# A change to a kernel

A Trainium2 kernel in raw Bass. Each change is traced through the code before it is run; then its result is given, and at the end why.

## The inputs

From the reference program:

~~~python
kernel_name = 'mk_xattn_ffn_d1_seqx_r4_7b0150'
~~~

The reference program's inputs, by name, type and shape:

~~~text
x: float32 [8, 256, 256]
ctx_1024: float32 [8, 256, 256]
mask_BxS2_bf1: bool [8, 256]
mask_BxSxS2_bf1: bool [8, 256, 256]
L0_xattn_Wq: float32 [256, 256]
L0_xattn_Wk: float32 [256, 256]
L0_xattn_Wv: float32 [256, 256]
L0_xattn_Wo: float32 [256, 256]
L0_xattn_bo: float32 [256]
L0_ffn_w_gate: float32 [8, 256]
L0_ffn_W1: float32 [8, 256, 1024]
L0_ffn_b1: float32 [8, 1024]
L0_ffn_W2: float32 [8, 1024, 256]
L0_ffn_b2: float32 [8, 256]
~~~

## The kernel

This version passes the check below. Parts that the changes do not touch are left out, as marked.

~~~python
from contextlib import ExitStack
import numpy as np
import concourse.bass as bass
from concourse import mybir
F32 = mybir.dt.float32
F32R = mybir.dt.float32r
BF16 = mybir.dt.bfloat16
U8 = mybir.dt.uint8
I32 = mybir.dt.int32
I16 = mybir.dt.int16
ALU = mybir.AluOpType
ACT = mybir.ActivationFunctionType
AX = mybir.AxisListType
P = 128
LN_EPS = 1e-5
BIG = 2.0 ** 100
FAR = 2.0 ** 17
class Step:
    def __init__(self, ctx, nc, name, by=1):
        self.sem, self.by, self.count, self.waited = ctx.enter_context(nc.semaphore(name)), by, 0, {}
    def did(self, instruction):
        instruction.then_inc(self.sem, self.by)
        self.count += self.by
def need(engine, step, count=None):
    count = step.count if count is None else count
    if count > step.waited.get(engine, 0):
        engine.wait_ge(step.sem, count)
        step.waited[engine] = count
class Queue:
    def __init__(self, engine):
        self.engine, self.kept = engine, []
    def _keep(self, call, args, kwargs):
        entry = Entry(call, args, kwargs)
        self.kept.append(entry)
        return entry
    def matmul(self, *args, **kwargs):
        return self._keep(self.engine.matmul, args, kwargs)
    def transpose(self, *args, **kwargs):
        return self._keep(self.engine.transpose, args, kwargs)
    def wait_ge(self, *args):
        return self._keep(self.engine.wait_ge, args, {})
    def write(self, masked):
        for entry in self.kept:
            kwargs = dict(entry.kwargs)
            unmasked = kwargs.pop("unmasked", {})
            if not masked:
                if unmasked is None:
                    continue
                kwargs.update(unmasked)
            instruction = entry.call(*entry.args, **kwargs)
            for sem, by in entry.raised:
                instruction.then_inc(sem, by)
class Entry:
    def __init__(self, call, args, kwargs):
        self.call, self.args, self.kwargs, self.raised = call, args, kwargs, []
    def then_inc(self, sem, by):
        self.raised.append((sem, by))
def build(nc, x, ctxT, pad, pad_c_in, mask, maskT, WqT_in, WkT_in, WvT_in, WoT_in, bo, wgT_in, W1, b1T_in, W2, b2, out):
    pe, dve, act, pool, sp = nc.tensor, nc.vector, nc.scalar, nc.gpsimd, nc.sync
    NB, L, E = x.shape
    NE, _, F = W1.shape
    D = 16
    H = E // D
    TT = L // P
    KC = E // P
    NT = NB * TT
    HALF = 4 * D
    MQ = H * HALF // P
    MF = F // P
    OQ = 4
    OS = P // OQ
    SCALE = 1.0 / float(np.sqrt(D))
    TS = 256
    TOP = 2
    REGION = NT * P + TS
    EXTRA = (TOP * NT * P - NE) // TS
    NTILE = NE + EXTRA
    MORE = NT * P // TS - 1
    assert TT == 2 and KC == 2 and H == 16 and MQ == 8
    x_d = x.rearrange("n (t p) e -> n p t e", p=P)
    c_d = ctxT.rearrange("n (k p) l -> n p k l", p=P)
    m_d = mask.rearrange("n (t p) k -> n p t k", p=P)
    mT_d = maskT.rearrange("n (t p) q -> n p t q", p=P)
    out_d = out.rearrange("n (t p) e -> p (n t) e", p=P)
    lists = nc.dram_tensor("lists", [NE * REGION, E], F32, kind="Internal").ap()
    results = nc.dram_tensor("results", [NTILE * TS, E], F32, kind="Internal").ap()
    top = ExitStack()
    with top:
        def step(name, by=1):
            return Step(top, nc, name, by)
        def sb(ctx, name, shape, dt=F32):
            return ctx.enter_context(nc.sbuf_tensor(name, shape, dt))
        ident = sb(top, "ident", [P, P])
        x2 = sb(top, "x2", [P, NT, E])
        b1T = sb(top, "b1T", [P, NE * MF])
        less = sb(top, "less", [P, NE, NE])
        base = sb(top, "base", [P, NE])
        place = sb(top, "place", [P, NT, NE])
        chosen = sb(top, "chosen", [P, NT, NE], BF16)
        weight = sb(top, "weight", [P, NT, NE])
        run = sb(top, "run", [P, NE], BF16)
        onesb = sb(top, "onesb", [P, P], BF16)
        zero = sb(top, "zero", [P, TS // P, E])
        w1_in = [sb(top, "w1_in0", [P, KC, F])]
        w2_in = [sb(top, "w2_in0", [P, MF, E])]
        A = ExitStack()
        bank = [A.enter_context(nc.psum_tensor(f"bank{i}", [P, 512], F32)) for i in range(8)]
        s1_bank, s2_bank, pv_bank = bank[0:2], bank[2:4], bank[4]
        MISC = (5, 6, 7)
        WqT = [sb(A, f"WqT{i}", [P, KC, E], F32R) for i in range(2)]
        WkT = [sb(A, f"WkT{i}", [P, KC, E], F32R) for i in range(2)]
        WvT = [sb(A, f"WvT{i}", [P, KC, E], F32R) for i in range(2)]
        WoT = [sb(A, f"WoT{i}", [P, KC, E], F32R) for i in range(2)]
        WgT = sb(A, "WgT", [P, KC, NE])
        bo_b = sb(A, "bo_b", [P, E])
        padB = sb(A, "padB", [P, NT])
        padR = sb(A, "padR", [P, NB, L], BF16)
        identb = sb(A, "identb", [P, P], BF16)
        before = sb(A, "before", [P, P], BF16)
# ... lines 120 to 123 left out
        nbig = sb(A, "nbig", [P, 1])
        xin = [sb(A, f"xin{i}", [P, TT, E]) for i in range(2)]
        cin = [sb(A, f"cin{i}", [P, KC, L]) for i in range(2)]
        min_ = [sb(A, f"min{i}", [P, 2, TT, L], U8) for i in range(2)]
        stats = [sb(A, f"stats{i}", [P, TT, 6]) for i in range(2)]
        mv = [sb(A, f"mv{i}", [P, TT, 2]) for i in range(2)]
        ve = [sb(A, f"ve{i}", [P, TT]) for i in range(2)]
        rstd = [sb(A, f"rstd{i}", [P, TT]) for i in range(2)]
        free_ = sb(A, "free_", [P, TT])
        nanb = sb(A, "nanb", [P, NT])
        Bq = [sb(A, f"Bq{i}", [P, TT, L], BF16) for i in range(3)]
        Bk = [sb(A, f"Bk{i}", [P, TT, L], BF16) for i in range(3)]
        Q = [sb(A, f"Q{i}", [P, MQ, L], F32R) for i in range(3)]
        K = [sb(A, f"K{i}", [P, MQ, L], F32R) for i in range(3)]
        V = [sb(A, f"V{i}", [P, TT, H, OS]) for i in range(3)]
        any_mask = sb(A, "any_mask", [P, 1], I32)
        first = ExitStack()
        Wst = sb(first, "Wst", [P, 4, KC, E])
        pad_c = sb(first, "pad_c", [P, NT], U8)
        pad_r = sb(first, "pad_r", [P, NB, L], U8)
        masks_in = sb(first, "masks_in", [P, NB * L * L // P], U8)
        least = sb(first, "least", [P, 2])
        open_ = sb(first, "open_", [P, 1], BF16)
        rows16 = sb(first, "rows16", [P, D])
        rowsm = sb(first, "rowsm", [P, 1])
        ld_w = step("ld_w", 16)
        ld_x = [step(f"ld_x{i}", 16) for i in range(2)]
        ld_c = [step(f"ld_c{i}", 16) for i in range(2)]
        ld_m = [step(f"ld_m{i}", 16) for i in range(2)]
        ld_w1 = [step(f"ld_w1{i}", 16) for i in range(2)]
        ld_w2 = [step(f"ld_w2{i}", 16) for i in range(2)]
        st_list = [step(f"st_list{i}", 16) for i in range(2)]
        st_zero = step("st_zero", 16)
        ld_masks = step("ld_masks", 16)
        pe_flag, dve_flag = step("pe_flag"), step("dve_flag")
        pool_c = step("pool_c")
        dve_c = step("dve_c")
        pe_misc, act_misc, dve_misc = step("pe_misc"), step("act_misc"), step("dve_misc")
        act_bq, dve_bk, dve_lo = step("act_bq"), step("dve_bk"), step("dve_lo")
        pe_s1, dve_max = step("pe_s1"), step("dve_max")
        pe_s2, act_exp = step("pe_s2"), step("act_exp")
        pe_pv, dve_ot = step("pe_pv"), step("dve_ot")
        dve_ln, pool_ln, pool_x2 = step("dve_ln"), step("pool_ln"), step("pool_x2")
        dve_gate, act_gate = step("dve_gate"), step("act_gate")
        for i, w in enumerate((WkT_in, WqT_in, WvT_in, WoT_in)):
            ld_w.did(act.dma_start(Wst[:, i], w.rearrange("(k p) f -> p k f", p=P)))
        ld_w.did(act.dma_start(WgT[:], wgT_in.rearrange("(k p) e -> p k e", p=P)))
        ld_w.did(act.dma_start(b1T[:], b1T_in))
        ld_w.did(act.dma_start(bo_b[:], bo.rearrange("(o e) -> o e", o=1).to_broadcast([P, E])))
        ld_w.did(act.dma_start(pad_c[:], pad_c_in))
        ld_w.did(act.dma_start(pad_r[:].rearrange("p n l -> p (n l)"), pad.rearrange("(o n) l -> o (n l)", o=1)
                               .to_broadcast([P, NB * L])))
        made = {}
        def load(n):
            need(sp, dve_ln)
            need(sp, pool_ln)
            need(sp, pool_x2)
            need(sp, act_misc)
            need(sp, dve_lo)
            need(sp, act_bq)
            need(sp, dve_bk)
            ld_c[n % 2].did(sp.dma_start(cin[n % 2][:], c_d[n]))
            ld_x[n % 2].did(sp.dma_start(xin[n % 2][:], x_d[n]))
            ld_m[n % 2].did(sp.dma_start(min_[n % 2][:, 0], m_d[n]))
            ld_m[n % 2].did(sp.dma_start(min_[n % 2][:, 1], mT_d[n]))
        load(0)
        ld_masks.did(sp.dma_start(masks_in[:], mask.rearrange("n q k -> (n q k)").rearrange("(p f) -> p f", p=P)))
        load(1)
        pool_c.did(pool.memset(ident[:], 0.0))
        pool_c.did(pool.memset(half[:], -0.5))
        pool_c.did(pool.memset(nbig[:], -BIG))
        pool_c.did(pool.memset(less[:], 1.0))
        pool_c.did(pool.memset(before[:], 1.0))
        pool_c.did(pool.memset(onesb[:], 1.0))
        pool_c.did(pool.memset(run[:], 0.0))
        pool_c.did(pool.memset(zero[:], 0.0))
        for e in range(NE):
            pool_c.did(pool.memset(base[:, e:e + 1], float(e * REGION)))
        need(pool, pool_c)
        pool_c.did(pool.affine_select(out=ident[:], in_=ident[:], compare_op=ALU.not_equal, fill=1.0, base=0,
                                      pattern=[[-1, P]], channel_multiplier=1))
        pool_c.did(pool.affine_select(out=less[:], in_=less[:], compare_op=ALU.is_gt, fill=0.0, base=0,
                                      pattern=[[1, NE], [-1, NE]], channel_multiplier=0))
        pool_c.did(pool.affine_select(out=before[:], in_=before[:], compare_op=ALU.is_gt, fill=0.0, base=0,
                                      pattern=[[1, P]], channel_multiplier=-1))
        for i in range(3):
            pool_c.did(pool.memset(V[i][:, :, :, D:], 0.0))
        need(pool, pool_c)
        for i in range(3):
            pool_c.did(pool.memset(V[i][:, :, :, D:D + 1], 1.0))
        need(sp, pool_c)
        for e in range(NE):
            st_zero.did(sp.dma_start(lists[e * REGION:e * REGION + TS, :].rearrange("(t p) e -> p t e", p=P), zero[:]))
        ld_w1[0].did(sp.dma_start(w1_in[0][:], W1[0].rearrange("(k p) f -> p k f", p=P)))
        ld_w2[0].did(sp.dma_start(w2_in[0][:], W2[0].rearrange("(m p) d -> p m d", p=P)))
        need(dve, pool_c)
        i4 = ident[:].rearrange("p (a c d) -> p a c d", c=4, d=D)
        dve_c.did(dve.tensor_reduce(rows16[:], ident[:].rearrange("p (a h) -> p h a", h=D), AX.X, ALU.add))
        dve_c.did(dve.tensor_reduce(rowsm[:], i4[:, :, 0:2, :].rearrange("p a c d -> p a (c d)"), AX.XY, ALU.add))
        dve_c.did(dve.tensor_copy(identb[:], ident[:]))
        need(dve, dve_c)
        dve_c.did(dve.tensor_scalar(sel[:], rows16[:].rearrange("p (h o) -> p h o", o=1).to_broadcast([P, H, P]),
                                    rowsm[:], None, ALU.mult))
        features = ident[:].rearrange("p (s o d) -> p s o d", o=1, d=D).to_broadcast([P, P // D, 2, D])
        for part in range(2):
            for other in range(2):
                for rows_ in (pick_q[part][:, :, other::2, :], pick_k[part][:, :, 2 * other:2 * other + 2, :]):
                    dve_c.did(dve.tensor_scalar(rows_, features, float(part == other), None, ALU.mult))
        need(dve, ld_masks)
        need(dve, ld_w)
        dve_flag.did(dve.tensor_reduce(least[:, 0:1], masks_in[:].bitcast(I16), AX.X, ALU.min))
        dve_flag.did(dve.tensor_reduce(least[:, 1:2], pad_c[:], AX.X, ALU.min))
        need(dve, dve_flag)
        dve_flag.did(dve.scalar_tensor_tensor(open_[:], least[:, 0:1], 257.0, least[:, 1:2], ALU.is_ge, ALU.mult))
        need(pe, dve_flag)
        need(pe, pool_c)
        pe_flag.did(pe.matmul(bank[MISC[0]][:, 0:1], onesb[:], open_[:], start=True, stop=True))
        need(dve, pe_flag)
        dve_flag.did(dve.tensor_scalar(any_mask[:], bank[MISC[0]][:, 0:1], float(P), None, ALU.is_lt))
        need(pe, dve_flag)
        hidden_keys = pe.value_load(any_mask[0:1, 0:1], min_val=0, max_val=1)
        pe = Queue(nc.tensor)
        readers = {b: () for b in MISC}
        turns, given = list(MISC), []
        def take():
            if not turns:
                turns.append(given.pop(0))
            b = turns.pop(0)
            for stage, count in readers[b]:
                need(pe, stage, count)
            return b
        def claim():
            while not turns:
                yield
            return take()
        def give(b):
            readers[b] = ((act_misc, act_misc.count), (dve_misc, dve_misc.count))
            given.append(b)
        def parts(src, hi, lo):
            act_misc.did(act.activation(hi, src, ACT.Copy))
            need(dve, act_misc)
            dve_misc.did(dve.tensor_tensor(lo, src, hi.bitcast(F32), ALU.subtract))
        need(act, ld_w)
        need(dve, ld_w)
        need(pe, pool_c)
        need(pe, dve_c)
        for i, w in enumerate((WkT, WqT, WvT, WoT)):
            parts(Wst[:, i], w[0][:], w[1][:])
        need(pe, act_misc)
        need(pe, dve_misc)
        dve_misc.did(dve.tensor_scalar(padB[:], pad_c[:], BIG, None, ALU.mult))
        dve_misc.did(dve.tensor_scalar(padR[:], pad_r[:], BIG, -2.0 * BIG, ALU.mult, ALU.add))
        weights_done = dve_misc.count
        first.close()
        for engine in (act, dve, pool):
            need(engine, pe_misc)
            need(engine, dve_misc)
            need(engine, dve_c)
        xn = sb(A, "xn", [P, TT, E])
        xT = [sb(A, f"xT{i}", [P, KC, L], F32R) for i in range(2)]
        cT = [sb(A, f"cT{i}", [P, KC, L], F32R) for i in range(2)]
        flat = [[sb(A, f"flat{w}{i}", [P, KC, L], F32R) for i in range(2)] for w in range(2)]
        nmax = [sb(A, f"nmax{i}", [P, H, TT]) for i in range(2)]
        mrep = sb(A, "mrep", [P, TT, 2, 4, H])
        mT = [sb(A, f"mT{i}", [P, L], F32R) for i in range(2)]
        prob = [sb(A, f"prob{i}", [P, TT, L]) for i in range(3)]
        OT = [[sb(A, f"OT{i}{q}", [P, L]) for q in range(H // OQ)] for i in range(2)]
        rden = sb(A, "rden", [P, H])
        ao = sb(A, "ao", [P, TT, E])
        aT = [sb(A, f"aT{i}", [P, KC, L], F32R) for i in range(2)]
        x2n = [sb(A, f"x2n{i}", [P, TT, E]) for i in range(2)]
        yT = sb(A, "yT", [P, KC, L])
        lg = sb(A, "lg", [P, TT, NE])
        mx = sb(A, "mx", [P, TT])
        sm = sb(A, "sm", [P, TT])
        gate = sb(A, "gate", [P, TT, NE])
        larger = sb(A, "larger", [P, TT, NE, NE])
        equal = sb(A, "equal", [P, TT, NE, NE])
        rank = sb(A, "rank", [P, TT, NE])
        off = sb(A, "off", [P, TT, NE])
        ends = sb(A, "ends", [P, 2, TT])
        rows = [sb(A, f"rows{i}", [P, 2, TT], I32) for i in range(2)]
        pool_c.did(pool.memset(mrep[:], 0.0))
        def wait_made(tag):
            while tag not in made:
                yield
            for stage, count in made[tag]:
                need(pe, stage, count)
        read = {}
        def turn_rows(source, src, tag, dst):
            while source not in made:
                yield
            b = yield from claim()
            yield from wait_made(source)
            for kc in range(KC):
                for t in range(TT):
                    i = pe.transpose(bank[b][:, kc * L + t * P:kc * L + t * P + P], src[:, t, kc * P:(kc + 1) * P],
                                     ident[:])
            pe_misc.did(i)
            here = read[source] = pe_misc.count
            yield
            need(act, pe_misc, here)
            need(dve, pe_misc, here)
            v = bank[b][:].rearrange("p (k l) -> p k l", k=KC)
            if len(dst) == 2:
                parts(v, dst[0][:], dst[1][:])
            else:
                act_misc.did(act.activation(dst[0][:], v, ACT.Copy))
            give(b)
            here = ((act_misc, act_misc.count), (dve_misc, dve_misc.count))
            yield
            made[tag] = here
        def split_ctx(n):
            need(act, ld_c[n % 2])
            need(act, pe_misc, read.get(("c", n - 1), 0))
            act_misc.did(act.activation(cT[0][:], cin[n % 2][:], ACT.Copy))
            need(dve, ld_c[n % 2])
            need(dve, act_misc)
            dve_lo.did(dve.tensor_tensor(cT[1][:], cin[n % 2][:], cT[0][:].bitcast(F32), ALU.subtract))
            here = ((act_misc, act_misc.count), (dve_lo, dve_lo.count))
            yield
            made["c", n] = here
        def product(o, lhs, rhs):
            terms = [(lhs[a], rhs[c], kc) for kc in range(KC) for a, c in ((0, 0), (0, 1), (1, 0))]
            for j, (l, r, kc) in enumerate(terms):
                i = pe.matmul(o, l(kc), r(kc), start=(j == 0), stop=(j == len(terms) - 1))
            return i
        def norm(n, which, src, dst, last_read):
            need(dve, pool_ln)
            for t in range(TT):
                dve_ln.did(dve.bn_stats(stats[which][:, t], src[:, t]))
            yield
            need(dve, dve_ln)
            for t in range(TT):
                dve_ln.did(dve.bn_aggr(mv[which][:, t], stats[which][:, t]))
            need(pool, dve_ln)
            pool_ln.did(pool.tensor_scalar(ve[which][:], mv[which][:, :, 1], LN_EPS, None, ALU.add))
            need(pool, pool_ln)
            pool_ln.did(pool.tensor_tensor(rstd[which][:], ve[which][:], half[:], ALU.pow))
            here = pool_ln.count
            yield
            yield
            need(dve, pool_ln, here)
            need(dve, pe_misc, read.get(last_read, 0))
            for t in range(TT):
                dve_ln.did(dve.tensor_scalar(dst[:, t], src[:, t], mv[which][:, t, 0:1], rstd[which][:, t:t + 1],
                                             ALU.subtract, ALU.mult))
            here = ((dve_ln, dve_ln.count),)
            yield
            made[("xn", "x2n")[which], n] = here
        def norm1(n):
            need(dve, ld_x[n % 2])
            need(pool, ld_x[n % 2])
            need(pool, ld_w)
            for t in range(TT):
                pool_x2.did(pool.tensor_tensor(x2[:, n * TT + t], xin[n % 2][:, t], bo_b[:], ALU.add))
            yield from norm(n, 0, xin[n % 2], xn, ("xn", n - 1))
        def masks(n):
            need(act, ld_m[n % 2])
            need(act, dve_misc, weights_done)
            need(act, pe_s1, max(n - 2, 0) * H)
            for t in range(TT):
                act_bq.did(act.activation(Bq[n % 3][:, t], min_[n % 2][:, 0, t], ACT.Identity, bias=nbig[:],
                                          scale=padB[:, n * TT + t:n * TT + t + 1]))
            here = act_bq.count
            yield
            need(dve, ld_m[n % 2])
            need(dve, pe_s2, max(n - 2, 0) * H)
            dve_bk.did(dve.scalar_tensor_tensor(
                Bk[n % 3][:], min_[n % 2][:, 1], BIG, padR[:, n:n + 1].to_broadcast([P, TT, L]), ALU.mult, ALU.add))
            yield
            need(dve, act_bq, here)
            need(dve, dve_misc)
            dve_misc.did(dve.tensor_reduce(free_[:], Bq[n % 3][:], AX.X, ALU.max))
            need(dve, dve_misc)
            dve_misc.did(dve.tensor_scalar(free_[:], free_[:], 0.0, None, ALU.is_ge))
            yield
            need(dve, dve_misc)
            dve_misc.did(dve.reciprocal(free_[:], free_[:]))
            yield
            need(dve, dve_misc)
            dve_misc.did(dve.tensor_tensor(nanb[:, n * TT:(n + 1) * TT], free_[:], free_[:], ALU.subtract))
        def project(n, which, w, src):
            tag = (("x", "c")[which], n)
            while tag not in made:
                yield
            b = yield from claim()
            yield from wait_made(tag)
            for m in range(KC):
                i = product(bank[b][:, m * L:(m + 1) * L],
                            [lambda kc, m=m, q=q: w[q][:, kc, m * P:(m + 1) * P] for q in range(2)],
                            [lambda kc, q=q: src[q][:, kc, :] for q in range(2)])
            pe_misc.did(i)
            here = pe_misc.count
            yield
            need(act, pe_misc, here)
            need(dve, pe_misc, here)
            parts(bank[b][:].rearrange("p (k l) -> p k l", k=KC), flat[which][0][:], flat[which][1][:])
            give(b)
            here = ((act_misc, act_misc.count), (dve_misc, dve_misc.count))
            yield
            made[("q", "k")[which], n] = here
        def heads_rows(n, which, pick, m0, dst):
            tag = (("q", "k")[which], n)
            while tag not in made:
                yield
            b = yield from claim()
            yield from wait_made(tag)
            for m in range(m0, m0 + 2):
                chunk, s = divmod(2 * m, P // D)
                for part in range(2):
                    i = pe.matmul(bank[b][:, (m - m0) * L:(m - m0 + 1) * L], pick[part][:, s:s + 2].rearrange(
                        "p s c d -> p (s c d)"), flat[which][part][:, chunk, :], start=(part == 0), stop=(part == 1))
            pe_misc.did(i)
            here = pe_misc.count
            yield
            need(act, pe_misc, here)
            need(act, pe_s2, max(n - 2, 0) * H)
            act_misc.did(act.activation(dst[n % 3][:, m0:m0 + 2].rearrange("p m l -> p (m l)"), bank[b][:], ACT.Copy))
            give(b)
            ready[n] = ((act_misc, act_misc.count), (act_bq, act_bq.count))
        def values(n):
            b = yield from claim()
            for t in range(TT):
                i = product(bank[b][:, t * E:(t + 1) * E],
                            [lambda kc, t=t, q=q: cT[q][:, kc, t * P:(t + 1) * P] for q in range(2)],
                            [lambda kc, q=q: WvT[q][:, kc, :] for q in range(2)])
            pe_misc.did(i)
            here = pe_misc.count
            read["c", n] = here
            yield
            need(act, pe_misc, here)
            need(act, pool_c)
            need(act, pe_pv, max(n - 2, 0) * H)
            act_misc.did(act.activation(V[n % 3][:, :, :, 0:D],
                                        bank[b][:].rearrange("p (t h d) -> p t h d", t=TT, d=D), ACT.Copy))
            give(b)
            made["V", n] = ((act_misc, act_misc.count),)
        ready, maxima = {}, {}
        def max_rows(n):
            nm = nmax[n % 2][:].rearrange("p h (t o) -> p t o h", o=1).to_broadcast([P, TT, 2, H])
            hi, lo = mrep[:, :, :, 0, :], mrep[:, :, :, 1, :]
            need(dve, dve_max, (n + 1) * H)
            need(dve, pe_misc, read.get(("mrep", n - 1), 0))
            need(dve, pool_c)
            dve_misc.did(dve.tensor_copy(hi.bitcast(F32R), nm))
            need(dve, dve_misc)
            dve_misc.did(dve.tensor_tensor(lo.bitcast(F32R), nm, hi, ALU.subtract))
            written = dve_misc.count
            yield
            b = yield from claim()
            need(pe, dve_misc, written)
            for t in range(TT):
                i = pe.transpose(bank[b][:, t * P:(t + 1) * P], mrep[:, t].rearrange("p a c h -> p (a c h)"), ident[:])
            pe_misc.did(i)
            here = read["mrep", n] = pe_misc.count
            yield
            need(act, pe_misc, here)
            need(act, pe_s2, max(n - 1, 0) * H)
            act_misc.did(act.activation(mT[n % 2][:], bank[b][:, 0:L], ACT.Copy))
            give(b)
            maxima[n] = act_misc.count
        def head(g):
            n, h = divmod(g, H)
            return n, h, slice((h % 2) * HALF, (h % 2 + 1) * HALF), h // 2
        def scores_for_max(g):
            n, h, r, m = head(g)
            b = s1_bank[g % 2]
            for stage, count in ready[n]:
                need(pe, stage, count)
            need(pe, dve_max, max(g - 1, 0))
            pe.matmul(b[:], identb[:], Bq[n % 3][:].rearrange("p t l -> p (t l)"), start=True, stop=False,
                      unmasked=None)
            for t in range(TT):
                i = pe.matmul(b[:, t * L:(t + 1) * L], Q[n % 3][r, m, t * P:(t + 1) * P], K[n % 3][r, m, :],
                              start=False, stop=(t == TT - 1), unmasked=dict(start=True, stop=True))
            pe_s1.did(i)
        def take_max(g):
            n, h, _, _ = head(g)
            need(dve, pe_s1, g + 1)
            if h == 0:
                need(dve, dve_misc)
            dve_max.did(dve.tensor_reduce(nmax[n % 2][:, h, :], s1_bank[g % 2][:].rearrange("p (t k) -> p t k", t=TT),
                                          AX.X, ALU.max, negate=True))
        def scores(g):
            n, h, r, m = head(g)
# ... lines 510 to 522 left out
        def exponentials(g):
            need(act, pe_s2, g + 1)
            need(act, pe_pv, max(g - 2, 0))
            act_exp.did(act.activation(prob[g % 3][:].rearrange("p t l -> p (t l)"), s2_bank[g % 2][:], ACT.Exp,
                                       scale=SCALE))
# ... lines 528 to 540 left out
        def copy_out(g):
            n, h, _, _ = head(g)
            need(dve, pe_pv, g + 1)
            need(dve, pe_misc, read.get(("OT", n - 2), 0))
            dve_ot.did(dve.tensor_copy(OT[n % 2][h // OQ][:], pv_bank[:, 0:L]))
# ... lines 546 to 570 left out
        def output(n):
# ... lines 572 to 574 left out
            b = yield from claim()
            yield from wait_made(("a", n))
            for t in range(TT):
                i = product(bank[b][:, t * E:(t + 1) * E],
# ... lines 579 to 592 left out
        def route(n):
            while ("y", n) not in made:
                yield
            b = yield from claim()
            yield from wait_made(("y", n))
            for t in range(TT):
                for kc in range(KC):
# ... lines 600 to 607 left out
            def over(v):
                return v.rearrange("p (t o) -> p t o", o=1).to_broadcast([P, TT, NE])
# ... lines 610 to 633 left out
            dve_gate.did(dve.tensor_tensor(equal[:], equal[:], less[:].rearrange("p (o e) j -> p o e j", o=1)
                                           .to_broadcast(shape), ALU.mult))
            need(dve, dve_gate)
            dve_gate.did(dve.tensor_tensor(larger[:], larger[:], equal[:], ALU.add))
            need(dve, dve_gate)
            dve_gate.did(dve.tensor_reduce(rank[:], larger[:], AX.X, ALU.add))
            need(dve, dve_gate)
            T = slice(n * TT, (n + 1) * TT)
            dve_gate.did(dve.tensor_scalar(chosen[:, T], rank[:], float(TOP), None, ALU.is_lt))
            here = dve_gate.count
            yield
            yield
            yield
            b = yield from claim()
            need(pe, dve_gate, here)
            for t in range(TT):
                terms = [(before, chosen[:, n * TT + t])] + [(onesb, chosen[:, n * TT + u]) for u in range(t)]
                terms.append((onesb, run[:]))
                for k, (m, c) in enumerate(terms):
                    i = pe.matmul(bank[b][:, t * NE:(t + 1) * NE], m[:], c, start=(k == 0), stop=(k == len(terms) - 1))
            pe_misc.did(i)
            here = pe_misc.count
            need(dve, dve_gate)
            dve_gate.did(dve.tensor_tensor(weight[:, T], chosen[:, T], lg[:], ALU.mult))
            yield
            need(dve, pe_misc, here)
            dve_misc.did(dve.tensor_tensor(place[:, T], bank[b][:, 0:TT * NE].rearrange("p (t e) -> p t e", e=NE),
                                           base[:].rearrange("p (o e) -> p o e", o=1).to_broadcast([P, TT, NE]),
                                           ALU.add))
            give(b)
# ... lines 664 to 667 left out
            need(dve, dve_misc)
            dve_gate.did(dve.scalar_tensor_tensor(off[:], chosen[:, T], -FAR, place[:, T], ALU.mult, ALU.add))
            need(dve, dve_gate)
            dve_gate.did(dve.tensor_reduce(ends[:, 0], off[:], AX.X, ALU.min))
            need(dve, dve_gate)
            dve_gate.did(dve.tensor_tensor(off[:], chosen[:, T], place[:, T], ALU.mult))
            need(dve, dve_gate)
            dve_gate.did(dve.tensor_reduce(ends[:, 1], off[:], AX.X, ALU.max))
            need(dve, dve_gate)
            need(dve, st_list[n % 2])
            dve_gate.did(dve.tensor_scalar(rows[n % 2][:, 0], ends[:, 0], FAR, None, ALU.add))
            dve_gate.did(dve.tensor_copy(rows[n % 2][:, 1], ends[:, 1]))
            yield
            yield
            need(pool, dve_gate)
            need(pool, dve_ln)
            need(pool, st_zero)
            for t in range(TT):
                for k in range(TOP):
                    if t or k:
                        yield
                    st_list[n % 2].did(pool.indirect_dma_start(
                        out=lists, out_offset=bass.IndirectOffsetOnAxis(ap=rows[n % 2][:, k, t:t + 1], axis=0),
                        in_=x2n[n % 2][:, t], in_offset=None))
        LAG2, LAGV = 19, 20
        starts = {}
        def at(g, piece):
            starts.setdefault(g, []).append(piece)
        for n in range(NB):
            g0 = (n - 1) * H
            if n >= 2:
                at(g0 - 8, lambda n=n: iter([load(n)]))
            at(g0 - 2, lambda n=n: norm1(n))
            at(g0 + 0, lambda n=n: split_ctx(n))
            at(g0 + 1, lambda n=n: masks(n))
            at(g0 + 2, lambda n=n: project(n, 1, WkT, cT))
            for k, g in enumerate((2, 4, 6, 6)):
                at(g0 + g, lambda n=n, k=k: heads_rows(n, 1, pick_k, 2 * k, K))
            at(g0 + 3, lambda n=n: turn_rows(("xn", n), xn, ("x", n), xT))
            at(g0 + 5, lambda n=n: project(n, 0, WqT, xT))
            for k, g in enumerate((8, 8, 11, 13)):
                at(g0 + g, lambda n=n, k=k: heads_rows(n, 0, pick_q, 2 * k, Q))
            at(g0 + 15, lambda n=n: values(n))
            at((n + 1) * H, lambda n=n: max_rows(n))
            g1 = n * H + H - 1 + LAGV + 1
            at(g1 + 0, lambda n=n: divide(n, 0))
            at(g1 + 0, lambda n=n: divide(n, 1))
            at(g1 + 3, lambda n=n: turn_rows(("ao", n), ao, ("a", n), aT))
            at(g1 + 5, lambda n=n: output(n))
            at(g1 + 12, lambda n=n: turn_rows(("x2n", n), x2n[n % 2], ("y", n), [yT]))
            at(g1 + 13, lambda n=n: route(n))
        NG = NB * H
        going = []
        for g in range(min(starts), max(starts) + 2 * H):
            turns += given
            given.clear()
# ... lines 724 to 736 left out
            for piece in starts.get(g, []):
                p = piece()
                if next(p, "end") != "end":
                    going.append(p)
        assert not going
        with nc.tensor.If(hidden_keys):
            pe.write(masked=True)
        with nc.tensor.Else():
            pe.write(masked=False)
        pe = nc.tensor
        A.close()
        for engine in (sp, act, dve, pe, pool):
            for stage in (act_bq, dve_bk, dve_lo, pe_misc, dve_misc, act_misc, pe_pv, pe_s2, act_exp, dve_ln, dve_gate, dve_ot, pool_ln,
                          pool_x2):
                need(engine, stage)
        w1_in.append(sb(top, "w1_in1", [P, KC, F]))
        w2_in.append(sb(top, "w2_in1", [P, MF, E]))
        W1p = [[sb(top, f"W1p{i}{q}", [P, KC, F], F32R) for q in range(2)] for i in range(2)]
        W2p = [[sb(top, f"W2p{i}{q}", [P, MF, E], F32R) for q in range(2)] for i in range(2)]
        b2_in = [sb(top, f"b2_in{i}", [P, E]) for i in range(4)]
        b1c = [sb(top, f"b1c{i}", [P, MF]) for i in range(3)]
        xg = [sb(top, f"xg{i}", [P, TS // P, E]) for i in range(2)]
        xgT = [[sb(top, f"xgT{i}{q}", [P, KC, TS], F32R) for q in range(2)] for i in range(2)]
        hf = [sb(top, f"hf{i}", [P, 2, TS]) for i in range(2)]
        hp = [[sb(top, f"hp{i}{q}", [P, MF, TS], F32R) for q in range(2)] for i in range(2)]
        y = [sb(top, f"y{i}", [P, TS // P, E]) for i in range(2)]
        x_bank = [top.enter_context(nc.psum_tensor("x_bank", [P, 512], F32))]
        h_bank = [top.enter_context(nc.psum_tensor(f"h_bank{i}", [P, 2, TS], F32)) for i in range(4)]
        y_bank = [top.enter_context(nc.psum_tensor(f"y_bank{i}", [P, TS // P, E], F32)) for i in range(2)]
        n_bank = top.enter_context(nc.psum_tensor("n_bank", [P, NE], F32))
        count = sb(top, "count", [P, NE])
# ... lines 768 to 806 left out
            def row(v, shape):
                return v.rearrange("p (o e) -> p o e", o=1).to_broadcast(shape)
            def col(v, shape):
                return v.rearrange("p (e o) -> p e o", o=1).to_broadcast(shape)
# ... lines 811 to 990 left out
        def bias1(i):
            if i < NE:
                return b1T[:, i * MF:(i + 1) * MF]
            e = dve.value_load(table[0:1, 1, i - NE:i - NE + 1], min_val=0, max_val=NE - 1)
            need(dve, act_h, (i - 2) * MF)
            need(dve, act_b1)
            dve_b1.did(dve.tensor_copy(b1c[i % 3][:], b1T[:, bass.ds(e * MF, MF)]))
            return b1c[i % 3][:]
# ... lines 999 to 1012 left out
        def gelu(i, pair, bias):
            need(act, pe_h, i * (MF // 2) + pair + 1)
            need(act, dve_h, max(dve_h.count - 1, 0))
            need(act, act_hi, max(act_hi.count - 1, 0))
            need(act, dve_b1, max(i - NE + 1, 0))
            for u in range(2):
                m = 2 * pair + u
                act_h.did(act.activation(hf[pair % 2][:, u], h_bank[pair][:, u], ACT.Gelu, bias=bias[:, m:m + 1]))
        def hidden_parts(i, pair):
            k = i % 2
            c = slice(2 * pair, 2 * pair + 2)
            need(act, act_h)
            need(act, pe_y)
            act_hi.did(act.activation(hp[k][0][:, c], hf[pair % 2][:], ACT.Copy))
            need(dve, act_hi)
            dve_h.did(dve.tensor_tensor(hp[k][1][:, c], hf[pair % 2][:], hp[k][0][:, c].bitcast(F32), ALU.subtract))
        def outputs(i, t):
            k = i % 2
            need(pe, dve_h, h_done[i])
            need(pe, dve_w2, 2 * (i + 1))
            need(pe, dve_y)
            terms = [(m, a, c) for m in range(MF) for a, c in ((0, 0), (0, 1), (1, 0))]
            for j, (m, a, c) in enumerate(terms):
                ins = pe.matmul(y_bank[k][:, t, :], hp[k][a][:, m, t * P:(t + 1) * P], W2p[k][c][:, m, :],
                                start=(j == 0), stop=(j == len(terms) - 1))
            if t == TS // P - 1:
                pe_y.did(ins)
        def store(i):
            k = i % 2
            need(dve, pe_y, i + 1)
            need(dve, ld_b2[i % 4])
            need(dve, st_y)
            for t in range(TS // P):
                dve_y.did(dve.tensor_tensor(y[k][:, t], y_bank[k][:, t], b2_in[i % 4][:], ALU.add))
            need(sp, dve_y)
            st_y.did(sp.dma_start(results[i * TS:(i + 1) * TS, :].rearrange("(t p) e -> p t e", p=P), y[k][:]))
# ... lines 1049 to 1053 left out
        for j, which in ((0, 0), (0, 1), (1, 0)):
# ... lines 1055 to 1090 left out
        def gather(T):
            need(pool, dve_o)
            for k in range(TOP):
                ld_r[T % 4].did(pool.indirect_dma_start(
                    out=got[k][T % 4][:], out_offset=None, in_=results,
                    in_offset=bass.IndirectOffsetOnAxis(ap=index[:, k, T:T + 1], axis=0)))
# ... lines 1097 to 1110 left out
def kernel(x, ctx_1024, mask_BxS2_bf1, mask_BxSxS2_bf1, L0_xattn_Wq, L0_xattn_Wk, L0_xattn_Wv, L0_xattn_Wo,
# ... lines 1112 to 1122 left out
    for name, a in named.items():
# ... lines 1124 to 1127 left out
        args[name] = nc.dram_tensor(f"in_{name}", a.shape, mybir.dt.from_np(a.dtype), kind="ExternalInput").ap()
    out = nc.dram_tensor("out_0", np.shape(x), F32, kind="ExternalOutput").ap()
# ... lines 1130 to 1133 left out
~~~

## The check

Each version is built for the chip and then run in the instruction-level simulator with its race detector on. The run must end, and the outputs must be finite and agree with the reference within bounds. A version can fail by a data race, a semaphore race, a deadlock, NaN or inf, wrong values, a read of memory that it has not written, or a refusal by the build. The simulator fills memory that was never written with NaN and refuses most reads of bytes that still belong to an earlier tile.

## Change 1, to the kernel above

~~~diff
--- before.py
+++ after.py
@@ -137,15 +137,16 @@
         K = [sb(A, f"K{i}", [P, MQ, L], F32R) for i in range(3)]
         V = [sb(A, f"V{i}", [P, TT, H, OS]) for i in range(3)]
         any_mask = sb(A, "any_mask", [P, 1], I32)
-        first = ExitStack()
-        Wst = sb(first, "Wst", [P, 4, KC, E])
-        pad_c = sb(first, "pad_c", [P, NT], U8)
-        pad_r = sb(first, "pad_r", [P, NB, L], U8)
-        masks_in = sb(first, "masks_in", [P, NB * L * L // P], U8)
-        least = sb(first, "least", [P, 2])
-        open_ = sb(first, "open_", [P, 1], BF16)
-        rows16 = sb(first, "rows16", [P, D])
-        rowsm = sb(first, "rowsm", [P, 1])
+        Wst = w1_in[0][:].rearrange("p k f -> p (k f)").rearrange("p (w k e) -> p w k e", w=4, k=KC)
+        start_bytes = w2_in[0][:].rearrange("p m e -> p (m e)").bitcast(U8)
+        pad_c = sb(A, "pad_c", [P, NT], U8)
+        masks_in = start_bytes[:, 0:NB * L * L // P]
+        pad_r = start_bytes[:, NB * L * L // P:NB * L * L // P + NB * L]
+        least = sb(A, "least", [P, 2])
+        open_ = sb(A, "open_", [P, 1], BF16)
+        rows16 = sb(A, "rows16", [P, D])
+        rowsm = sb(A, "rowsm", [P, 1])
+        mrep = sb(A, "mrep", [P, TT, 2, 4, H])
         ld_w = step("ld_w", 16)
         ld_x = [step(f"ld_x{i}", 16) for i in range(2)]
         ld_c = [step(f"ld_c{i}", 16) for i in range(2)]
@@ -155,6 +156,7 @@
         st_list = [step(f"st_list{i}", 16) for i in range(2)]
         st_zero = step("st_zero", 16)
         ld_masks = step("ld_masks", 16)
+        ld_p = [step(f"ld_p{i}", 16) for i in range(3)]
         pe_flag, dve_flag = step("pe_flag"), step("dve_flag")
         pool_c = step("pool_c")
         dve_c = step("dve_c")
@@ -165,14 +167,16 @@
         pe_pv, dve_ot = step("pe_pv"), step("dve_ot")
         dve_ln, pool_ln, pool_x2 = step("dve_ln"), step("pool_ln"), step("pool_x2")
         dve_gate, act_gate = step("dve_gate"), step("act_gate")
-        for i, w in enumerate((WkT_in, WqT_in, WvT_in, WoT_in)):
-            ld_w.did(act.dma_start(Wst[:, i], w.rearrange("(k p) f -> p k f", p=P)))
+        for i, w in enumerate((WkT_in, WqT_in)):
+            ld_p[i].did(act.dma_start(Wst[:, i], w.rearrange("(k p) f -> p k f", p=P)))
+        ld_p[2].did(act.dma_start(pad_c[:], pad_c_in))
+        ld_w.did(act.dma_start(bo_b[:], bo.rearrange("(o e) -> o e", o=1).to_broadcast([P, E])))
+        ld_w.did(act.dma_start(pad_r, pad.rearrange("(o n) l -> o (n l)", o=1)
+                               .to_broadcast([P, NB * L])))
+        for i, w in enumerate((WvT_in, WoT_in)):
+            ld_w.did(act.dma_start(Wst[:, 2 + i], w.rearrange("(k p) f -> p k f", p=P)))
         ld_w.did(act.dma_start(WgT[:], wgT_in.rearrange("(k p) e -> p k e", p=P)))
         ld_w.did(act.dma_start(b1T[:], b1T_in))
-        ld_w.did(act.dma_start(bo_b[:], bo.rearrange("(o e) -> o e", o=1).to_broadcast([P, E])))
-        ld_w.did(act.dma_start(pad_c[:], pad_c_in))
-        ld_w.did(act.dma_start(pad_r[:].rearrange("p n l -> p (n l)"), pad.rearrange("(o n) l -> o (n l)", o=1)
-                               .to_broadcast([P, NB * L])))
         made = {}
         def load(n):
             need(sp, dve_ln)
@@ -187,21 +191,23 @@
             ld_m[n % 2].did(sp.dma_start(min_[n % 2][:, 0], m_d[n]))
             ld_m[n % 2].did(sp.dma_start(min_[n % 2][:, 1], mT_d[n]))
         load(0)
-        ld_masks.did(sp.dma_start(masks_in[:], mask.rearrange("n q k -> (n q k)").rearrange("(p f) -> p f", p=P)))
+        ld_masks.did(sp.dma_start(masks_in, mask.rearrange("n q k -> (n q k)").rearrange("(p f) -> p f", p=P)))
         load(1)
         pool_c.did(pool.memset(ident[:], 0.0))
+        pool_c.did(pool.memset(onesb[:], 1.0))
+        need(pool, pool_c)
+        pool_c.did(pool.affine_select(out=ident[:], in_=ident[:], compare_op=ALU.not_equal, fill=1.0, base=0,
+                                      pattern=[[-1, P]], channel_multiplier=1))
+        ident_done = pool_c.count
         pool_c.did(pool.memset(half[:], -0.5))
         pool_c.did(pool.memset(nbig[:], -BIG))
         pool_c.did(pool.memset(less[:], 1.0))
         pool_c.did(pool.memset(before[:], 1.0))
-        pool_c.did(pool.memset(onesb[:], 1.0))
         pool_c.did(pool.memset(run[:], 0.0))
         pool_c.did(pool.memset(zero[:], 0.0))
         for e in range(NE):
             pool_c.did(pool.memset(base[:, e:e + 1], float(e * REGION)))
         need(pool, pool_c)
-        pool_c.did(pool.affine_select(out=ident[:], in_=ident[:], compare_op=ALU.not_equal, fill=1.0, base=0,
-                                      pattern=[[-1, P]], channel_multiplier=1))
         pool_c.did(pool.affine_select(out=less[:], in_=less[:], compare_op=ALU.is_gt, fill=0.0, base=0,
                                       pattern=[[1, NE], [-1, NE]], channel_multiplier=0))
         pool_c.did(pool.affine_select(out=before[:], in_=before[:], compare_op=ALU.is_gt, fill=0.0, base=0,
@@ -211,12 +217,18 @@
         need(pool, pool_c)
         for i in range(3):
             pool_c.did(pool.memset(V[i][:, :, :, D:D + 1], 1.0))
-        need(sp, pool_c)
-        for e in range(NE):
-            st_zero.did(sp.dma_start(lists[e * REGION:e * REGION + TS, :].rearrange("(t p) e -> p t e", p=P), zero[:]))
-        ld_w1[0].did(sp.dma_start(w1_in[0][:], W1[0].rearrange("(k p) f -> p k f", p=P)))
-        ld_w2[0].did(sp.dma_start(w2_in[0][:], W2[0].rearrange("(m p) d -> p m d", p=P)))
-        need(dve, pool_c)
+        pool_c.did(pool.memset(mrep[:], 0.0))
+        def fill_lists():
+            need(sp, pool_c)
+            need(sp, dve_flag)
+            need(sp, act_misc)
+            need(sp, dve_misc)
+            for e in range(NE):
+                st_zero.did(sp.dma_start(lists[e * REGION:e * REGION + TS, :].rearrange("(t p) e -> p t e", p=P),
+                                         zero[:]))
+            ld_w1[0].did(sp.dma_start(w1_in[0][:], W1[0].rearrange("(k p) f -> p k f", p=P)))
+            ld_w2[0].did(sp.dma_start(w2_in[0][:], W2[0].rearrange("(m p) d -> p m d", p=P)))
+        need(dve, pool_c, ident_done)
         i4 = ident[:].rearrange("p (a c d) -> p a c d", c=4, d=D)
         dve_c.did(dve.tensor_reduce(rows16[:], ident[:].rearrange("p (a h) -> p h a", h=D), AX.X, ALU.add))
         dve_c.did(dve.tensor_reduce(rowsm[:], i4[:, :, 0:2, :].rearrange("p a c d -> p a (c d)"), AX.XY, ALU.add))
@@ -229,20 +241,6 @@
             for other in range(2):
                 for rows_ in (pick_q[part][:, :, other::2, :], pick_k[part][:, :, 2 * other:2 * other + 2, :]):
                     dve_c.did(dve.tensor_scalar(rows_, features, float(part == other), None, ALU.mult))
-        need(dve, ld_masks)
-        need(dve, ld_w)
-        dve_flag.did(dve.tensor_reduce(least[:, 0:1], masks_in[:].bitcast(I16), AX.X, ALU.min))
-        dve_flag.did(dve.tensor_reduce(least[:, 1:2], pad_c[:], AX.X, ALU.min))
-        need(dve, dve_flag)
-        dve_flag.did(dve.scalar_tensor_tensor(open_[:], least[:, 0:1], 257.0, least[:, 1:2], ALU.is_ge, ALU.mult))
-        need(pe, dve_flag)
-        need(pe, pool_c)
-        pe_flag.did(pe.matmul(bank[MISC[0]][:, 0:1], onesb[:], open_[:], start=True, stop=True))
-        need(dve, pe_flag)
-        dve_flag.did(dve.tensor_scalar(any_mask[:], bank[MISC[0]][:, 0:1], float(P), None, ALU.is_lt))
-        need(pe, dve_flag)
-        hidden_keys = pe.value_load(any_mask[0:1, 0:1], min_val=0, max_val=1)
-        pe = Queue(nc.tensor)
         readers = {b: () for b in MISC}
         turns, given = list(MISC), []
         def take():
@@ -263,28 +261,46 @@
             act_misc.did(act.activation(hi, src, ACT.Copy))
             need(dve, act_misc)
             dve_misc.did(dve.tensor_tensor(lo, src, hi.bitcast(F32), ALU.subtract))
-        need(act, ld_w)
-        need(dve, ld_w)
+        for i, w in enumerate((WkT, WqT)):
+            need(act, ld_p[i])
+            need(dve, ld_p[i])
+            parts(Wst[:, i], w[0][:], w[1][:])
+        parts_kq = ((act_misc, act_misc.count), (dve_misc, dve_misc.count))
+        need(dve, ld_masks)
+        need(dve, ld_p[2])
+        dve_flag.did(dve.tensor_reduce(least[:, 0:1], masks_in.bitcast(I16), AX.X, ALU.min))
+        dve_flag.did(dve.tensor_reduce(least[:, 1:2], pad_c[:], AX.X, ALU.min))
+        need(dve, dve_flag)
+        dve_flag.did(dve.scalar_tensor_tensor(open_[:], least[:, 0:1], 257.0, least[:, 1:2], ALU.is_ge, ALU.mult))
+        need(pe, dve_flag)
+        need(pe, pool_c, ident_done)
+        pe_flag.did(pe.matmul(bank[MISC[0]][:, 0:1], onesb[:], open_[:], start=True, stop=True))
+        need(dve, pe_flag)
+        dve_flag.did(dve.tensor_scalar(any_mask[:], bank[MISC[0]][:, 0:1], float(P), None, ALU.is_lt))
+        need(pe, dve_flag)
+        hidden_keys = pe.value_load(any_mask[0:1, 0:1], min_val=0, max_val=1)
+        pe = Queue(nc.tensor)
+        for stage, count in parts_kq:
+            need(pe, stage, count)
         need(pe, pool_c)
         need(pe, dve_c)
-        for i, w in enumerate((WkT, WqT, WvT, WoT)):
-            parts(Wst[:, i], w[0][:], w[1][:])
-        need(pe, act_misc)
-        need(pe, dve_misc)
         dve_misc.did(dve.tensor_scalar(padB[:], pad_c[:], BIG, None, ALU.mult))
-        dve_misc.did(dve.tensor_scalar(padR[:], pad_r[:], BIG, -2.0 * BIG, ALU.mult, ALU.add))
         weights_done = dve_misc.count
-        first.close()
-        for engine in (act, dve, pool):
-            need(engine, pe_misc)
-            need(engine, dve_misc)
-            need(engine, dve_c)
+        def more_weights():
+            need(dve, ld_w)
+            need(act, ld_w)
+            dve_misc.did(dve.tensor_scalar(padR[:].rearrange("p n l -> p (n l)"), pad_r, BIG, -2.0 * BIG, ALU.mult, ALU.add))
+            need(dve, dve_misc)
+            yield
+            for i, w in enumerate((WvT, WoT)):
+                parts(Wst[:, 2 + i], w[0][:], w[1][:])
+                yield
+            made["W"] = ((act_misc, act_misc.count), (dve_misc, dve_misc.count))
         xn = sb(A, "xn", [P, TT, E])
         xT = [sb(A, f"xT{i}", [P, KC, L], F32R) for i in range(2)]
         cT = [sb(A, f"cT{i}", [P, KC, L], F32R) for i in range(2)]
         flat = [[sb(A, f"flat{w}{i}", [P, KC, L], F32R) for i in range(2)] for w in range(2)]
         nmax = [sb(A, f"nmax{i}", [P, H, TT]) for i in range(2)]
-        mrep = sb(A, "mrep", [P, TT, 2, 4, H])
         mT = [sb(A, f"mT{i}", [P, L], F32R) for i in range(2)]
         prob = [sb(A, f"prob{i}", [P, TT, L]) for i in range(3)]
         OT = [[sb(A, f"OT{i}{q}", [P, L]) for q in range(H // OQ)] for i in range(2)]
@@ -303,7 +319,6 @@
         off = sb(A, "off", [P, TT, NE])
         ends = sb(A, "ends", [P, 2, TT])
         rows = [sb(A, f"rows{i}", [P, 2, TT], I32) for i in range(2)]
-        pool_c.did(pool.memset(mrep[:], 0.0))
         def wait_made(tag):
             while tag not in made:
                 yield
@@ -443,7 +458,10 @@
             give(b)
             ready[n] = ((act_misc, act_misc.count), (act_bq, act_bq.count))
         def values(n):
+            while "W" not in made:
+                yield
             b = yield from claim()
+            yield from wait_made("W")
             for t in range(TT):
                 i = product(bank[b][:, t * E:(t + 1) * E],
                             [lambda kc, t=t, q=q: cT[q][:, kc, t * P:(t + 1) * P] for q in range(2)],
@@ -693,6 +711,8 @@
         starts = {}
         def at(g, piece):
             starts.setdefault(g, []).append(piece)
+        at(-H - 2, more_weights)
+        at(-H // 2, lambda: iter([fill_lists()]))
         for n in range(NB):
             g0 = (n - 1) * H
             if n >= 2:
~~~

### Trace

1. Hunks in order.
- `first` disappears. `Wst` becomes a view of `w1_in[0]`. `masks_in` and `pad_r` become byte views of `w2_in[0]`. `pad_c`, `least`, `open_`, `rows16` and `rowsm` move into `A`, where `mrep` is now allocated earlier.
- A semaphore list `ld_p` (3) is added. The K and Q weights use `ld_p[0]` and `ld_p[1]`, `pad_c` uses `ld_p[2]`, and the rest stay on `ld_w`.
- The pool memsets are reordered. `ident` and `onesb` come first, then `ident_done`; the others follow.
- `fill_lists()` takes over the zero stores and the first W1/W2 loads, with waits on `dve_flag`, `act_misc`, `dve_misc`. `mrep` is zeroed earlier. DVE now waits for `ident_done` only.
- The flag block moves behind the K/Q `parts`. PE waits on `parts_kq`.
- `more_weights` does `padR`, WvT and WoT as a piece. The waits of act, dve and pool after `first.close()` go away.
- `values` waits for `made["W"]`. Two new `at` entries are placed at -18 and -8.

2. Views. `Wst` needs KC*F = 4*KC*E, so F = 4*256 = 1024 and MF = 8. `w2_in[0]` then has 8*256*4 = 8192 bytes per partition. Masks take NB*65536/128 = 512*NB bytes and `pad_r` takes 256*NB, which together fit for NB up to 10. By the shape of `x`, NB is 8. The I16 bitcast starts at byte 0 over an even byte count, so it is aligned.

3. Does the W1 load overwrite staging that is still being read? `fill_lists` is traced at g = -8. `more_weights` starts at -18: `padR` is issued, then at -17 WvT, at -16 WoT, and at -15 `made["W"]` is set, provided the partly hidden loop steps each piece once per g. The SP waits cover the act copies, the DVE subtractions and `padR`, plus `dve_flag` for the mask reduction. Those readers themselves waited for `ld_p`, `ld_w` and `ld_masks`. Closed by `need(sp, dve_flag)`, `need(sp, act_misc)`, `need(sp, dve_misc)`.

4. Is the zero fill counted before the scatter waits on it? `route(0)` starts at g1 + 13 = 36 + 13 = 49, long after -8 in trace order, so `need(pool, st_zero)` sees the full count. SP issues `load(2)` at 16 - 8 = 8, after the fill. No cycle appears: the SP waits depend on DVE and act work whose inputs are already loaded.

5. `padR` and `padB`. `padR` is written at -18 and followed by `need(dve, dve_misc)`; its reader `masks(0)` is on DVE at -15. `padB` is written before `weights_done`, and act waits for exactly that count. Both are ordered.

6. PE side. The first flag matmul reads `onesb` and `open_`. `onesb` is the second pool instruction and the wait is for 3 (two memsets and the ident select), while `open_` is covered by `dve_flag`. The queued PE then waits for `parts_kq`, all of `pool_c`, and `dve_c`, which covers `before`, `sel`, `identb` and the picks. In `values(0)` at -1, `wait_made("W")` covers WvT. WoT shares that wait on the same PE.

7. Pool constants on DVE. The old full `need(dve, pool_c)` ordered `less`, `base`, `run` and `mrep`. The new one stops at 3. `max_rows(0)` at 16 carries `need(dve, pool_c)` before it touches `mrep`, and `route` runs at 49 and later. Those close.

8. Pool constants on act. `nbig` is written by `pool.memset(nbig[:], -BIG)`. After the reorder the counts are ident 1, onesb 2, select 3, half 4, nbig 5. The reader is act in `masks(0)`, at g0 + 1 = -15: `act.activation(Bq[...], ..., bias=nbig[:], ...)`. Which act wait orders it after count 5?
 - `need(act, ld_p[i])`, `need(act, ld_w)`: act-issued DMAs, with no pool dependence.
 - `split_ctx(0)` at -16: `need(act, ld_c[0])` plus `pe_misc` 0, which emits nothing.
 - `masks(0)`: `need(act, ld_m[0])`, where `load(0)` is issued by SP before any pool wait; `need(act, dve_misc, weights_done)`; and `pe_s1` 0, which emits nothing.

9. Does `weights_done` carry the pool order transitively? Before `padB`, DVE waited for `pool_c` >= 3, `dve_c`, `ld_p`, `act_misc`, `ld_masks`, `dve_flag` and `pe_flag`. PE, before the flag matmul, waited for `dve_flag` and `pool_c` >= 3. None reaches 5. DVE's wait on `pool_ln` in `norm(0)` comes after `padB`, so the count act waits for does not include it.

10. Could another act wait stand earlier? `values(0)` has `need(act, pool_c)`, but it starts only at -1, after the `Bq` activations. `turn_rows` at -13 and `project` at -14, with their act waits on `pe_misc`, also come later. In the old text, `need(dve, pool_c)` in full preceded every `dve_misc` increment, and act also waited for `dve_c`, so `nbig` was ordered. Both links are gone. Lines of the stepping loop are left out, but the printed score stages belong to heads g >= 0.

11. Effect. The engines are independent instruction streams ordered only through semaphores, as the Trainium skill's architecture overview says. The memset is short and act first waits for microseconds of DMA, so `nbig` probably holds -BIG in time and the values would be right. The pair write by pool, read by act is still unordered.

12. Space: `Wst` and the two large byte buffers no longer need their own room. The tensors that stay add roughly a hundred bytes to `A`. No sum can be formed, and the growth is small.

13. Weighing. Staging reuse, the later fill and the W pieces are closed by printed waits. What remains is the act read of `nbig` at `masks(0)`, guarded only up to `pool_c` = 3 while its write is the fifth increment. A race detector that follows semaphore order should report it on any schedule; NaN or an unwritten read would need the memset to be very late. The forecast is a data race.

Verdict before the run: it fails with a data race (chance of passing: 10 in 100).

### Result

The version failed with a data race.

~~~text
RaceCondition: Single-core race (core 0)
READ(nbig) without proper synchronization with prior op WRITE(nbig) which is Pool instruction #10, but this READ is only synchronized with Pool instructions through #8.
Prior Instruction I-74 :  PL Memset out=[dt.float32@nbig_set:[[1, 128], [1, 1]]] mode=Const constant=4051697664  update:S[pool_c]++1
Current Instruction I-178 : ACT Activation wait:S[dve_misc]>=3 out=[dt.bfloat16@Bq0_set:[[512, 128], [1, 256]]] in=[dt.uint8@min0_set:[[1024, 128], [1, 256]], dt.float32@nbig_set:[[1, 128], [1, 1]], dt.float32@padB_set:[[16, 128], [1, 1]], 0] func=ActivationFunctionType.Identity  update:S[act_bq]++1
~~~

## Trying a fix

Steps 8 to 10 found this fault. The Activation I-178 is the `Bq` write of `masks(0)`; its `dve_misc` wait for 3 reaches Pool only through instruction 8, while I-74, the `nbig` memset, is Pool instruction 10. A full `pool_c` wait on `act` before that read closes it.

~~~diff
--- before.py
+++ after.py
@@ -397,4 +397,5 @@
             need(act, ld_m[n % 2])
             need(act, dve_misc, weights_done)
+            need(act, pool_c)
             need(act, pe_s1, max(n - 2, 0) * H)
             for t in range(TT):
~~~

When `masks(0)` is traced, every printed `pool_c` increment is already issued, so the new wait covers the `nbig` memset. Those Pool instructions wait only on `pool_c` itself, so no cycle arises. DVE takes the full count in `max_rows` before `mrep`, `less` and `base`, and PE takes it at its queue's start. The left-out lines and the reuse of addresses after `A.close()` keep some risk of a second fault. Chance of passing: 87 in 100.

The patched version passed the check.

The pass confirms that `need(act, pool_c)` cures the fault, with the change kept; the patched version was not run on a chip. The wait takes the full count, so `act` also waits for the `V` and `mrep` memsets, more than `nbig` needs. A full `need(dve, pool_c)` before `padB` would also order the pair, but would hold DVE there. The forecast names the left-out lines as a risk.

## Why change 1 failed

The rule that decides is the checker's, as its message states it: a read has to be synchronized with the earlier write. The Trainium skill's architecture overview agrees that engines order each other only through semaphores and calls unsynced access a real hazard. Before the change, DVE took its full `pool_c` wait before its first instruction, so act's waits on `dve_c` and `dve_misc` both covered the `nbig` memset. The narrowing of DVE's wait and of PE's before the flag matmul alone breaks this: the removed `dve_c` wait would reach only `pool_c` 3 as well. A chip lacks the order too; the runs do not show whether it would read a stale bias.

The trace in hindsight. The forecast was right and so was its cause. Step 8 decided it by counting `nbig` as the fifth increment, and steps 9 and 10 closed the indirect routes.

Step 5 is false in a detail: "its reader `masks(0)` is on DVE at -15". The DVE read of `padR` stands after the first `yield`, so it is traced after the act part at -15, at -14 if the partly left-out loop steps each piece once per g. The order it claims still holds.

Step 7 is false where it lists `mrep` under the old full `need(dve, pool_c)`. The old `mrep` memset came later in the code, so that wait did not count it; `need(dve, pool_c)` in `max_rows` ordered it, before the change and after.

Step 4 leaves out PE, on whose results some of the DVE and act work that SP waits for depends; the patched version ended without a deadlock, so its conclusion stands.

Step 3 rested on the partly left-out stepping loop; the patched version passed with that staging reuse in it. Step 11's "probably holds -BIG in time" is a guess that the results leave open. The message's `padB` row has a step of 16. The steps count elements, so NT = 16 and NB = 8, inside step 2's bound of 10.

To carry over. When a full semaphore wait is narrowed to an early count or removed, list every read and write that it no longer covers and find, for each engine that overwrites those bytes or reads what was written, a wait or an explicit drain that reaches that access directly or through another engine.
